# A change to a kernel

A Trainium2 kernel in raw Bass. Each change is traced through the code before it is run; then its result is given, and at the end why.

## The inputs

From the reference program:

~~~python
kernel_name = 'mk_seq_postln_d2_jaxref_r4_d9ccb4'
~~~

The reference program's inputs, by name, type and shape:

~~~text
L0_attn_x: float32 [4, 512, 512]
L0_attn_W_qkv: float32 [512, 3072]
L0_attn_W_out: float32 [2048, 512]
L0_attn_s: float32 [1, 8, 4]
L0_ffn_lut: float32 [16]
L0_ffn_gate_idx: int32 [1376, 512]
L0_ffn_up_idx: int32 [1376, 512]
L0_ffn_down_idx: int32 [512, 1376]
L1_attn_W_Q: float32 [32, 512, 64]
L1_attn_W_K: float32 [8, 512, 64]
L1_attn_W_V: float32 [8, 512, 64]
L1_attn_W_O: float32 [8, 64, 512]
L1_ffn_w_gate_up: float32 [4096, 512]
L1_ffn_w_proj: float32 [512, 2048]
~~~

## The kernel

This version passes the check below. Parts that the changes do not touch are left out, as marked.

~~~python
import itertools
from contextlib import ExitStack
import concourse.bass as bass
from concourse import mybir
ALU = mybir.AluOpType
ACT = mybir.ActivationFunctionType
AX = mybir.AxisListType
F32 = mybir.dt.float32
F32R = mybir.dt.float32r
BF16 = mybir.dt.bfloat16
U16 = mybir.dt.uint16
I32 = mybir.dt.int32
P = 128
B, L, D = 4, 512, 512
KT = D // P
# ... lines 16 to 25 left out
INTER = 1376
IT = (INTER + P - 1) // P
LUT = 16
TW = 2 * KT * P + D
LUT_COLS = 2 * KT * INTER + IT * D
# ... lines 31 to 66 left out
FIRST_TILES = 3
LUT_CHUNKS_FIRST = -(-TW * FIRST_TILES // LC)
def lut_tiles(pairs, tile0):
    return [tuple(m[:] for m in tile0)] + [tuple(m[:, 0:TW] for m in pairs[it]) for it in range(1, FIRST_TILES)]
# ... lines 71 to 73 left out
UNITS = B * NKV
# ... lines 75 to 83 left out
def first_attention(s, pairs, tile0):
    nc = s.nc
    with ExitStack() as ctx:
# ... lines 87 to 184 left out
        tile_in = [sem(f"b_tile_in{i}") for i in range(FIRST_TILES)]
# ... lines 186 to 195 left out
        tiles = lut_tiles(pairs, tile0)
        norm, first_rows = s.norm, rows_of(s, 0)
        @block.sync
        def _(sp):
# ... lines 200 to 245 left out
            def load_tiles():
# ... lines 247 to 249 left out
                for it in range(FIRST_TILES):
                    sp.dma_start(tiles[it][1].bitcast(F32), lut_weights(s, it)).then_inc(tile_in[it], 16)
# ... lines 252 to 281 left out
        def _(pe):
            def turn_x(b, tiles=range(KT)):
                if tiles[0] == 0:
                    pe.wait_ge(x_in[b], 16)
                for kt in tiles:
# ... lines 287 to 314 left out
                                               spread[:, t, :, :].rearrange("p h d -> p (h d)"), s.ident[:])
                last.then_inc(rb_m, 1)
            def project_out(t, bank):
                tok = slice(P * t, P * (t + 1))
                mm3(nc, bank, [(o[0][:, p, tok], o[1][:, p, tok]) for p in range(NPAIR)],
                    [(wo[0][:, p, :], wo[1][:, p, :]) for p in range(NPAIR)]).then_inc(out_m, 1)
            def early_turn(g, b, st, before, this):
                u = B * g + b
                if st == 0 and this:
                    if before:
                        pe.wait_ge(o_norm, 2 * u - 1)
                    if b == 0 and before:
                        pe.wait_ge(raw_lo, 3 * g + 1)
                    project("q1", b, 0, 6)
                more = this and u + 1 < UNITS
                if st == 1 and more:
                    pe.wait_ge(rope_in, NBLOCK * u + 3)
                    if b == B - 1:
                        pe.wait_ge(raw_lo, 3 * g + 3)
                    project("kv", b + 1, 0, 4)
                if st == 2 and more:
                    project("kv", b + 1, 8, 12)
                if st == 3 and before:
                    if this:
                        pe.wait_ge(rope_in, NBLOCK * u + (4 if more else 3))
                    else:
# ... lines 341 to 348 stand in the diff
                    else:
                        pe.wait_ge(rope_in, NBLOCK * u + 4)
                    stand(s, pe)
                    transpose_v()
                if st == 5 and more:
                    project("q0", b + 1, 6, 12)
                if st in (6, 7) and before:
                    if this:
# ... lines 357 to 364 stand in the diff
                if st == 0 and this:
                    project("q1", b, 6, 12)
                if st == 1 and more:
                    project("kv", b + 1, 4, 8)
                if st == 4 and more:
                    pe.wait_ge(v_done, u + 2)
                    project("q0", b + 1, 0, 6)
                if st == 5 and before:
                    if more:
                        pe.wait_ge(rope_in, NBLOCK * u + 5)
                    elif this:
                        pe.wait_ge(o_norm, 2 * u)
                    if b == 1:
# ... lines 378 to 387 stand in the diff
                    else:
                        pe.wait_ge(rope_in, 5)
                    pe.wait_ge(spread_done, 2 * u + 1)
                    transpose_spread()
            def scores(g, b, st, before):
                u = B * g + b
                n = STEPS * u + st
                h, c = divmod(st, 2)
                if st == 0:
                    pe.wait_ge(stacked, 64 * (NBLOCK * u + 2))
                if st == 4:
                    pe.wait_ge(stacked, 64 * (NBLOCK * u + 3))
                if before or st >= 2:
                    pe.wait_ge(s_free, n - 1)
                banks = [2 * (st % 2) + i for i in range(2)]
                tiles = [2 * c + i for i in range(2)]
                for bank, t in zip(banks, tiles):
                    nc.tensor.matmul(s.S[:, bank, :], qs[:, h, P * t:P * (t + 1)], kh[:, b % 2, :],
                                     start=True, stop=False)
                for bank, t in zip(banks, tiles):
                    lo = max(0, t - 1) * P
                    nc.tensor.matmul(s.S[:, bank, lo:(t + 1) * P], ident_bf[:],
                                     window[:, 2 * P - ((t + 1) * P - lo):2 * P], start=False, stop=False)
                for bank, t in zip(banks, tiles):
                    last = nc.tensor.matmul(s.S[:, bank, :], qs[:, h, P * t:P * (t + 1)], kl[:, b % 2, :],
# ... lines 413 to 476 left out
        def _(pool):
# ... lines 478 to 484 left out
            def rope_rest(r, rows):
                pool.wait_ge(rope_hi, r + 1)
                nc.gpsimd.tensor_tensor(rope_l[rows, :], rope_x[rows, :], rope_h[rows, :].bitcast(F32),
                                        ALU.subtract).then_inc(rope_lo, 1)
# ... lines 489 to 502 left out
            def o_rest(pair, p):
                pool.wait_ge(o_hi, pair + 1)
                nc.gpsimd.tensor_tensor(o[1][:, p, :], o32[:], o[0][:, p, :].bitcast(F32),
                                        ALU.subtract).then_inc(o_lo, 1)
# ... lines 507 to 520 left out
            def weight_rest(count, part, whi, wlo):
                pool.wait_ge(raw_hi, count)
                nc.gpsimd.tensor_tensor(wlo, part, whi.bitcast(F32), ALU.subtract).then_inc(raw_lo, 1)
            def unit(g, b, before, this):
                u = B * g + b
                more = this and u + 1 < UNITS
                full, half = slice(0, P), slice(0, HD)
                for st in range(STEPS):
# ... lines 529 to 538 left out
                        spread_out(2 * u - 1)
                    if st == 1 and not this:
                        tile_rest(2)
                    if st == 1 and this:
                        for i in (1, 2):
                            candidate(u, i)
                            put_candidate(b, i)
                    if st == 2 and more and b == B - 1:
                        weight_rest(3 * g + 4, raw_w[:, :, W_REST], wq[0][:, :, W_REST], wq[1][:, :, W_REST])
                    if st == 3 and more:
                        rotate(NBLOCK * u + 3, half)
                    if st == 3 and this:
                        candidate(u, 3)
                        put_candidate(b, 3)
                    if st == 3 and more:
                        rope_rest(NBLOCK * u + 3, half)
                    if st == 4:
                        if before:
                            o_rest(2 * u - 1, 1)
                        if this:
                            candidate(u, 4)
                            put_candidate(b, 4)
                    if st == 5 and this:
                        denominators(2 * u, 0)
                        candidate(u, 5)
                        put_candidate(b, 5)
# ... lines 565 to 577 stand in the diff
                        candidate(u, 7)
                        put_candidate(b, 7)
                        if b == 0:
                            weight_rest(3 * g + 2, raw_o, wo[0][:], wo[1][:])
                        if not more:
                            tile_rest(1)
            def tile_rest(it):
                pool.wait_ge(tile_hi, it + 1)
                hi, lo = tiles[it]
                nc.gpsimd.tensor_tensor(lo, lo.bitcast(F32), hi.bitcast(F32), ALU.subtract).then_inc(tile_lo, 1)
            weight_rest(1, raw_w, wq[0][:], wq[1][:])
            pool.wait_ge(const_in, 16 * 5)
            rotate(0, slice(0, HD))
            rope_rest(0, slice(0, HD))
            pool.wait_ge(rope_lo, 1)
            for count in (rope_cos, rope_sin, rope_r, rope_lo):
                pool.sem_inc(count, 1)
            pool.wait_ge(lut_diff, 1)
            for b in range(B):
                unit(0, b, b > 0, True)
            for g in range(1, NKV):
                for b in range(B):
                    unit(g, b, True, True)
            unit(NKV, 0, True, False)
        @block.scalar
        def _(act):
# ... lines 604 to 658 left out
            def weight_split(count, part, whi):
                act.wait_ge(raw_in, 16 * count)
                nc.scalar.copy(whi, part).then_inc(raw_hi, 1)
            def unit(g, b, before, this):
                u = B * g + b
                more = this and u + 1 < UNITS
                full, half = slice(0, P), slice(0, HD)
                for st in range(STEPS):
                    late = this if st >= 5 else before
                    if this if st >= 1 else before:
                        negated_maximum(g, b, st)
                    if st % 2 and late:
                        if before or st > 5:
                            low_half(g, b, st)
                        else:
                            low_half_first(g, b, st)
                    if this if st >= 3 else before:
                        j = STEPS * u + st - 3
                        for i in range(2):
                            act.wait_ge(t_ready, 2 * j + 1 + i)
                            nc.scalar.copy(pT[0][:, i, :], s.T[:, i, :]).then_inc(t_hi, 1)
                    if st == 0 and before:
                        o_split(2 * u - 2, 0)
                    if st == 2 and more:
                        rope_evacuate(NBLOCK * u + 3, None)
                    if st == 4 and before:
                        o_split(2 * u - 1, 1)
                    if st == 5 and more:
                        rope_evacuate(NBLOCK * u + 4, u + 2)
# ... lines 688 to 697 stand in the diff
                        continue
                    if st == 0:
# ... lines 700 to 707 stand in the diff
                        rope_split(NBLOCK * u + 4, full)
                    if st == 7 and b == 0:
                        if before:
                            act.wait_ge(out_m, QT * u)
                        weight_split(2 * g + 2, raw_o, wo[0][:])
                    if st == 5 and b == 2 and g + 1 < NKV:
                        act.wait_ge(rope_m, NBLOCK * u + 5)
                        weight_split(2 * g + 3, raw_w[:, :, W_FIRST], wq[0][:, :, W_FIRST])
                    if st == 1 and b == B - 1 and g + 1 < NKV:
                        act.wait_ge(rope_m, NBLOCK * u + 3)
                        weight_split(2 * g + 3, raw_w[:, :, W_REST], wq[0][:, :, W_REST])
            def tile_split(it):
                act.wait_ge(tile_in[it], 16)
                hi, lo = tiles[it]
                nc.scalar.copy(hi, lo.bitcast(F32)).then_inc(tile_hi, 1)
            def turned_high(b, which=range(KT)):
                for kt in which:
                    n = KT * b + kt
                    act.wait_ge(xt_ready, n + 1)
                    nc.scalar.copy(xT_hi[kt][:, L * b:L * (b + 1)], turn_banks[n % nturn]).then_inc(xt_hi, 1)
            turned_high(0, (0, 1))
            weight_split(1, raw_w, wq[0][:])
            turned_high(0, (2, 3))
            act.wait_ge(const_in, 16 * 5)
            nc.scalar.copy(window[:], rope_x[:, 0:2 * P]).then_inc(window_cast, 1)
            nc.scalar.copy(ident_bf[:], s.ident[:]).then_inc(window_cast, 1)
# ... lines 734 to 752 left out
        def _(dve):
# ... lines 754 to 794 left out
                nc.vector.tensor_tensor(xt, xt, bank, ALU.add).then_inc(x_added, 1)
            def rope_swap(r, rows):
                dve.wait_ge(rope_in, r + 1)
                stand(s, dve)
                nc.vector.stream_shuffle(rope_s[rows, :], rope_x[rows, :], SWAP16).then_inc(rope_sh, 1)
            def v_split(v_index, par):
                dve.wait_ge(v_m, v_index + 1)
                mv = s.M[:, 0:QT * HD].rearrange("p (t d) -> p t d", t=QT)
                nc.vector.tensor_copy(v[:, par, :, 0:HD], mv).then_inc(v_hi, 1)
                dve.wait_ge(v_hi, v_index + 1)
                nc.vector.tensor_tensor(v[:, par, :, HD:P], mv, v[:, par, :, 0:HD].bitcast(F32),
                                        ALU.subtract).then_inc(v_done, 1)
            def unit(g, b, before, this):
                u = B * g + b
                more = this and u + 1 < UNITS
                full, half = slice(0, P), slice(0, HD)
                for st in range(STEPS):
                    if st % 2 and (this if st >= 5 else before):
                        add_halves(g, b, st)
                    if st == 4 and more:
                        v_split(u + 1, (b + 1) % 2)
                    if this if st >= 3 else before:
                        for i in range(2):
                            dve.wait_ge(t_hi, 2 * (STEPS * u + st - 3) + 1 + i)
                            nc.vector.tensor_tensor(pT[1][:, i, :], s.T[:, i, :], pT[0][:, i, :].bitcast(F32),
                                                    ALU.subtract).then_inc(t_lo, 1)
# ... lines 821 to 832 stand in the diff
                        if before:
                            dve.wait_ge(nm_ready, STEPS * u)
                            stand(s, dve)
                        nc.vector.tensor_scalar(nsink_g[:], sink[:, bass.ds(GQ * g, GQ)], -1.0, None,
                                                ALU.mult).then_inc(sink_done, 1)
                    if st == 1 and before:
                        reciprocals(2 * u - 1)
                    if st == 5 and this:
# ... lines 841 to 848 stand in the diff
                        select(u - 1, 6)
                    if st == 0 and this:
                        rope_swap(NBLOCK * u + 2, full)
# ... lines 852 to 859 stand in the diff
                    if st == 1:
                        take_bit(1)
                    if st == 2:
                        if more:
                            rope_swap(NBLOCK * u + 3, half)
                        select(u, 1)
                    if st == 3:
                        take_bit(2)
                    if st == 4:
                        select(u, 2)
                        take_bit(3)
                    if st == 5:
                        if more:
                            rope_swap(NBLOCK * u + 4, full)
                        select(u, 3)
                    if st == 6:
                        select(u, 4)
                    if st == 7:
                        select(u, 5)
                        if more:
                            take_bit0(u + 1, b + 1)
            def x_first(t):
                return s.x[:, t, :]
            def turned_low(b, which=range(KT)):
                for kt in which:
                    n = KT * b + kt
                    cols = slice(L * b, L * (b + 1))
                    dve.wait_ge(xt_hi, n + 1)
                    nc.vector.tensor_tensor(xT_lo[kt][:, cols], turn_banks[n % nturn], xT_hi[kt][:, cols].bitcast(F32),
                                            ALU.subtract).then_inc(xt_lo, 1)
# ... lines 890 to 904 left out
            nc.vector.tensor_tensor(first_l, first_x, first_h.bitcast(F32), ALU.subtract).then_inc(first_lo, 1)
# ... lines 906 to 908 left out
            nc.vector.tensor_tensor(lut_step[:], ends[:, :, 1], ends[:, :, 0], ALU.subtract).then_inc(lut_diff, 1)
# ... lines 910 to 934 left out
def norm_stats(s, n, x_of, b, dve, half=None):
    nc = s.nc
    tiles = range(QT) if half is None else range(QT // 2 * half, QT // 2 * (half + 1))
    for t in tiles:
        nc.vector.bn_stats(n.stats[:, t, :], x_of(t)).then_inc(n.stats_done, 1)
    for t in tiles:
# ... lines 941 to 946 left out
def norm_apply(s, n, x_of, xn, b, dve, half=None):
    nc = s.nc
    if half != 1:
        dve.wait_ge(n.dev_done, b + 1)
        nc.vector.reciprocal(n.rstd[:], n.dev[:]).then_inc(n.rstd_done, 1)
        dve.wait_ge(n.rstd_done, b + 1)
    for t in range(QT) if half is None else range(QT // 2 * half, QT // 2 * (half + 1)):
        nc.vector.tensor_scalar(xn[:, t, :], x_of(t), n.mv[:, t, 0:1], n.rstd[:, t:t + 1],
                                ALU.subtract, ALU.mult).then_inc(n.xn_done, 1)
def norm_vector(s, n, x_of, xn, b, dve):
    norm_stats(s, n, x_of, b, dve)
    norm_apply(s, n, x_of, xn, b, dve)
NORM_IT = 3
def norm_between(s, n, xn, b, dve, step, x_of=None):
    x_of = x_of or (lambda t: s.x[:, QT * (b % B) + t, :])
    if step in (0, 1):
        norm_stats(s, n, x_of, b, dve, step)
    if step in (3, 4):
        norm_apply(s, n, x_of, xn, b, dve, step - 3)
def rows_of(s, b):
    return s.x[:, QT * (b % B):QT * (b % B + 1), :]
def norm_scalar(s, n, b, act):
    act.wait_ge(n.var_done, b + 1)
    s.nc.scalar.activation(n.dev[:], n.var[:], ACT.Sqrt).then_inc(n.dev_done, 1)
def transpose_tensor(s, n, xn, b, pe, tiles=range(KT)):
    nc = s.nc
    pe.wait_ge(n.xn_done, QT * b + QT)
    for kt in tiles:
        if kt >= 2:
            pe.wait_ge(n.t_lo, KT * b + kt - 1)
        for t in range(QT):
            last = nc.tensor.transpose(s.T[:, kt % 2, P * t:P * (t + 1)], xn[:, t, P * kt:P * (kt + 1)], s.ident[:])
        last.then_inc(n.t_ready, 1)
def transpose_scalar(s, n, xT, b, act, tiles=range(KT)):
    for kt in tiles:
        act.wait_ge(n.t_ready, KT * b + kt + 1)
        s.nc.scalar.copy(xT[0][:, kt, :], s.T[:, kt % 2, :]).then_inc(n.t_hi, 1)
def transpose_vector(s, n, xT, b, dve, tiles=range(KT)):
    for kt in tiles:
        dve.wait_ge(n.t_hi, KT * b + kt + 1)
# ... lines 987 to 995 stand in the diff
    return list(range(PIECES_FROM[n], PIECES_FROM[n + 1])) if 0 <= n < len(PIECES_PER) else []
WQ_PIECES = 8
WQ_COLS = KT * D // WQ_PIECES
def first_ffn(s, pairs, tile0, wq_sum):
    nc = s.nc
    spare = [[m[:, TW:] for m in pair] for pair in pairs[0:FIRST_TILES]]
    with ExitStack() as ctx:
        sb = lambda name, shape, dt=F32: ctx.enter_context(nc.sbuf_tensor(name, shape, dt))
        sem = lambda name: s.semaphore(name)
        n, xT = s.norm, s.xT
        rest = [sb(f"d_w_{m}", [P, LUT_COLS - FIRST_TILES * TW], F32R) for m in ("hi", "lo")]
        wq_part = sb("d_wq_part", [P, WQ_COLS])
        silu = sb("d_silu", [P, L])
        h = [[spare[1 + i][m] for i in range(2)] for m in range(2)]
        q_raw = [sb(f"d_q_raw{i}", [P, QP]) for i in range(4)]
        q_w = sb("d_q_w", [P, Q_SLOTS, QP], BF16)
        q_abs = sb("d_q_abs", [P, Q_SLOTS, QP], BF16)
        q_scale = sb("d_q_scale", [P, QP], BF16)
        q_t = sb("d_q_t", [P, 2, QP], BF16)
        blocks = sb("d_blocks", [P, P], BF16)
        w_in = [sem(f"d_w_in{i}") for i in range(IT - FIRST_TILES)]
        w_hi = sem("d_w_hi")
        w_lo = sem("d_w_lo")
        gate_ready = sem("d_gate_ready")
        up_ready = sem("d_up_ready")
# ... lines 1021 to 1027 left out
        blocks_cast = sem("d_blocks_cast")
# ... lines 1029 to 1041 left out
        tiles = lut_tiles(pairs, tile0)
        for it in range(FIRST_TILES, IT):
            c = TW * (it - FIRST_TILES)
            tiles.append(tuple(m[:, c:c + (2 * KT * width(it) + D)] for m in rest))
        @block.sync
        def _(sp):
            def load(it):
                sp.dma_start(tiles[it][1].bitcast(F32), lut_weights(s, it)).then_inc(w_in[it - FIRST_TILES], 16)
            sp.dma_start(q_raw[0][:, 0:P], s.blocks_d).then_inc(blocks_in, 16)
            s.clear_old(sp)
            sp.wait_ge(blocks_cast, 1)
# ... lines 1053 to 1062 left out
            for q in range(Q_PIECES):
                for it in range(FIRST_TILES, IT):
                    if pieces_of(0, it - FIRST_TILES)[1] == q:
# ... lines 1066 to 1073 left out
                i = (q - pieces_of(1, 0)[0]) // 2
                if q % 2 == 0 and 0 <= i < WQ_PIECES * (GQ - 1):
                    load_wq(i)
            for q in range(Q_PIECES - 3, Q_PIECES):
                store(q)
            for i in range(2):
                sp.wait_ge(q_out[i], 16 * (Q_PIECES // 2))
        @block.tensor
        def _(pe):
            def batch(b):
                def project(out, base, it):
                    w = width(it)
                    whi, wlo = tiles[it]
                    cols = [(base * KT + kt) * w for kt in range(KT)]
                    return mm3(nc, out, [(whi[:, c:c + w], wlo[:, c:c + w]) for c in cols],
                               [(xT[0][:, kt, :], xT[1][:, kt, :]) for kt in range(KT)])
                def finish(it):
                    whi, wlo = tiles[it]
                    k, c = width(it), 2 * KT * width(it)
                    pe.wait_ge(h_lo, IT * b + it + 1)
                    for t in range(QT):
                        tok = slice(P * t, P * (t + 1))
                        last = mm3(nc, s.S[:, t, :], [(h[0][it % 2][0:k, tok], h[1][it % 2][0:k, tok])],
                                   [(whi[0:k, c:c + D], wlo[0:k, c:c + D])], it == 0, it == IT - 1)
                    last.then_inc(down_done, 1)
                def sums(pieces):
# ... lines 1100 to 1105 stand in the diff
                pe.wait_ge(n.t_lo, KT * b + KT)
                for it in range(IT):
                    w = width(it)
                    pieces = pieces_of(b, it - 1)
                    if b == 0 and it >= FIRST_TILES:
                        pe.wait_ge(w_lo, it - FIRST_TILES + 1)
                    project(s.T[0:w, it % 2, :], 0, it).then_inc(gate_ready, 1)
                    sums(pieces[0:1])
                    pe.wait_ge(h_done, IT * b + it)
                    project(s.O[0:w, :], 1, it).then_inc(up_ready, 1)
                    sums(pieces[1:2])
                    if it == 1:
                        pe.wait_ge(x_added, QT * b)
                    if it == IT - 1:
                        pe.wait_ge(silu_done, IT * b + IT)
                        transpose_tensor(s, n, rows_of(s, b + 1), b + 1, pe, (0, 1))
                    if it >= 1:
                        finish(it - 1)
# ... lines 1124 to 1140 stand in the diff
                pool.wait_ge(wq_part_in, 16 * (i + 1))
                if i >= WQ_PIECES:
                    pool.wait_ge(wq_added, i)
                nc.gpsimd.tensor_tensor(wq_sum[:, cols], wq_sum[:, cols], wq_part[:], ALU.add).then_inc(wq_added, 1)
        @block.scalar
        def _(act):
            def weight_split(it):
                whi, wlo = tiles[it]
                act.wait_ge(w_in[it - FIRST_TILES], 16)
                nc.scalar.copy(whi, wlo.bitcast(F32)).then_inc(w_hi, 1)
            act.wait_ge(blocks_in, 16)
            nc.scalar.copy(blocks[:], q_raw[0][:, 0:P]).then_inc(blocks_cast, 1)
            def batch(b):
                for it in range(IT):
                    w = width(it)
                    act.wait_ge(gate_ready, IT * b + it + 1)
                    if IT * b + it > 0:
                        act.wait_ge(h_lo, IT * b + it)
                    nc.scalar.activation(silu[0:w, :], s.T[0:w, it % 2, :], ACT.Silu).then_inc(silu_done, 1)
                    act.wait_ge(h_done, IT * b + it + 1)
                    nc.scalar.copy(h[0][it % 2][0:w, :], silu[0:w, :]).then_inc(h_hi, 1)
                    if it == IT - 1:
                        transpose_scalar(s, n, xT, b + 1, act)
                    for q in pieces_of(b, it):
                        act.wait_ge(q_in[q % 4], 16 * (q // 4 + 1))
                        if q >= Q_SLOTS:
                            act.wait_ge(q_done, q - Q_SLOTS + 1)
                        nc.scalar.copy(q_w[:, q % Q_SLOTS, :], q_raw[q % 4][:])
# ... lines 1169 to 1181 stand in the diff
                                            ALU.mult, ALU.max).then_inc(q_scaled, 1)
                def quantise(q):
                    par = q % 2
                    a, t = q_abs[:, q % Q_SLOTS, :], q_t[:, par, :]
                    dve.wait_ge(q_scaled, q + 1)
                    if q >= 2:
                        dve.wait_ge(q_out[par], 16 * (q // 2))
                    nc.vector.scalar_tensor_tensor(t, q_scale[:], 0.5 + 2.0 ** -9, a,
                                                   ALU.mult, ALU.is_lt).then_inc(q_step, 1)
                    dve.wait_ge(q_step, 4 * q + 1)
                    nc.vector.tensor_tensor(t, t, q_scale[:], ALU.mult).then_inc(q_step, 1)
                    dve.wait_ge(q_step, 4 * q + 2)
                    nc.vector.tensor_tensor(t, t, a, ALU.subtract).then_inc(q_step, 1)
                    dve.wait_ge(q_step, 4 * q + 3)
                    nc.vector.tensor_tensor(t, t, a, ALU.add).then_inc(q_step, 1)
                    dve.wait_ge(q_step, 4 * q + 4)
                    nc.vector.scalar_tensor_tensor(t.bitcast(U16), q_w[:, q % Q_SLOTS, :].bitcast(U16), 0x8000, t.bitcast(U16),
                                                   ALU.bitwise_and, ALU.bitwise_or).then_inc(q_done, 1)
                for it in range(IT):
                    w = width(it)
                    pieces = pieces_of(b, it - 1)
                    for q in pieces[0:1]:
                        scale(q)
                        quantise(q)
                    dve.wait_ge(silu_done, IT * b + it + 1)
                    dve.wait_ge(up_ready, IT * b + it + 1)
                    nc.vector.tensor_tensor(silu[0:w, :], silu[0:w, :], s.O[0:w, :], ALU.mult).then_inc(h_done, 1)
                    for q in pieces[1:2]:
                        scale(q)
                    dve.wait_ge(h_hi, IT * b + it + 1)
                    nc.vector.tensor_tensor(h[1][it % 2][0:w, :], silu[0:w, :], h[0][it % 2][0:w, :].bitcast(F32),
                                            ALU.subtract).then_inc(h_lo, 1)
                    if it == IT - 1:
                        transpose_vector(s, n, xT, b + 1, dve, (0, 1))
                    for q in pieces[1:2]:
                        quantise(q)
# ... lines 1218 to 1224 stand in the diff
                    xt = s.x[:, QT * b + t, :]
                    nc.vector.tensor_tensor(xt, xt, s.S[:, t, :], ALU.add).then_inc(x_added, 1)
            for b in range(B):
                batch(b)
E_STEPS = 2 * NKV
E_ALL = B * E_STEPS
E_PAIRS = NKV // 2
E_SLOTS = 6
E_PROJECTIONS = {s: ("qkv"[s % 3], 1 + s // 3) for s in range(9)} | {11: ("q", 4), 12: ("k", 4), 13: ("v", 4)}
E_TURNED = {8: ("c", 0), 9: ("a", 1), 10: ("a", 3)}
E_OUTS = {9: 0, 10: 1, 14: 2, 15: 3}
def e_projection(n):
    if not 0 <= n < E_ALL or n % E_STEPS not in E_PROJECTIONS:
        return None
    name, j = E_PROJECTIONS[n % E_STEPS]
    g = E_PAIRS * (n // E_STEPS) + j
    return (name, g) if g < B * E_PAIRS else None
def e_turned(n, place):
    b, st = divmod(n, E_STEPS)
    if b >= B:
        return None
    if st == 9 and place == "c":
        return b + 1, 2
    at = E_TURNED.get(st)
    return (b + 1, at[1]) if at and at[0] == place else None
def e_out(n):
    b, st = divmod(n, E_STEPS)
# ... lines 1252 to 1255 left out
def second_attention(s, w, pool_of_rows):
    nc = s.nc
    with ExitStack() as ctx:
        sb = lambda name, shape, dt=F32: ctx.enter_context(nc.sbuf_tensor(name, shape, dt))
        sem = lambda name: s.semaphore(name)
        n_, xT = s.norm, s.xT
# ... lines 1262 to 1282 left out
        w_hi = sem("e_w_hi")
        w_lo = [sem(f"e_w_lo_{x}") for x in "qkvo"]
# ... lines 1285 to 1317 left out
        def _(sp):
# ... lines 1319 to 1328 left out
            sp.wait_ge(w_lo[1], 1)
# ... lines 1330 to 1343 left out
        def _(pe):
            freed = []
            def project(name, g, first, last, bank):
# ... lines 1347 to 1353 left out
                products = [(w[a][:, i, kt, cols], xT[x][:, kt, :]) for kt in range(KT) for a, x in ((0, 0), (0, 1), (1, 0))]
# ... lines 1355 to 1363 left out
            def turn_x(b, kt):
                pe.wait_ge(n_.xn_done, QT * (B + b + 1))
                pe.wait_ge(*freed.pop())
                for t in range(QT):
                    last = nc.tensor.transpose(s.M[:, P * t:P * (t + 1)], rows_of(s, b)[:, t, P * kt:P * (kt + 1)],
# ... lines 1369 to 1386 left out
            def project_out(b, t, bank):
                tok = slice(P * t, P * (t + 1))
                if b == 0:
                    pe.wait_ge(w_lo[3], 1)
# ... lines 1391 to 1394 left out
            def scores(n):
# ... lines 1396 to 1403 left out
                tiles = [(s.S[:, 2 * c + i, :], 2 * c + i) for i in range(2)]
                for bank, t in tiles:
# ... lines 1406 to 1408 left out
                for bank, t in tiles:
# ... lines 1410 to 1465 left out
            for name, bank in (("q", s.M[:]), ("k", s.O[:]), ("v", s.S[:, 3, :])):
                freed.clear()
                pe.wait_ge(w_lo["qkv".index(name)], 1)
# ... lines 1469 to 1476 left out
        def _(pool):
            def qk_rest(r):
                pool.wait_ge(qk_hi, r + 1)
                nc.gpsimd.tensor_tensor(lo[:], m32, hi[:].bitcast(F32), ALU.subtract).then_inc(qk_lo, 1)
# ... lines 1481 to 1486 left out
            def o_rest(g):
                pool.wait_ge(o_hi, g + 1)
                nc.gpsimd.tensor_tensor(o[1][:, g % E_SLOTS, :], o32[:, g % 2, :],
                                        o[0][:, g % E_SLOTS, :].bitcast(F32), ALU.subtract).then_inc(o_lo, 1)
# ... lines 1491 to 1501 left out
        def _(act):
# ... lines 1503 to 1518 left out
            def turned_high(b, kt, bank):
                act.wait_ge(n_.t_ready, KT * (B + b) + kt + 1)
                nc.scalar.copy(xT[0][:, kt, :], bank).then_inc(n_.t_hi, 1)
# ... lines 1522 to 1524 left out
            def exponentials(m):
# ... lines 1526 to 1531 left out
                if c == 0 and head < 2:
                    act.wait_ge(w_lo[2 if head else 3], 1)
# ... lines 1534 to 1553 left out
            def weight_split(i):
                act.wait_ge(w_in[i - 1], 16)
                nc.scalar.copy(w[0][:, i], probs[:, (i - 1) % 2]).then_inc(w_hi, 1)
            nc.scalar.copy(w[0][:, 0].rearrange("p k n -> p (k n)"), wq_sum[:]).then_inc(w_hi, 1)
# ... lines 1558 to 1585 left out
        def _(dve):
# ... lines 1587 to 1589 left out
            def turned_low(b, kt, bank):
                dve.wait_ge(n_.t_hi, KT * (B + b) + kt + 1)
                nc.vector.tensor_tensor(xT[1][:, kt, :], bank, xT[0][:, kt, :].bitcast(F32),
                                        ALU.subtract).then_inc(n_.t_lo, 1)
            def v_split(g):
# ... lines 1595 to 1600 left out
                nc.vector.tensor_tensor(v[:, g % 2, :, :, HD:P], mv, v[:, g % 2, :, :, 0:HD].bitcast(F32),
                                        ALU.subtract).then_inc(v_done, 1)
# ... lines 1603 to 1629 left out
            def norm(b, st):
                x_of = lambda t: rows_of(s, b)[:, t, :]
                if st in (0, 1):
                    norm_stats(s, n_, x_of, B + b, dve, st)
                if st in (4, 5):
                    norm_apply(s, n_, x_of, rows_of(s, b), B + b, dve, st - 4)
            def weight_rest(i):
                dve.wait_ge(w_hi, i + 1)
                nc.vector.tensor_tensor(w[1][:, i], probs[:, (i - 1) % 2], w[0][:, i].bitcast(F32),
                                        ALU.subtract).then_inc(w_lo[i], 1)
            dve.wait_ge(w_hi, 1)
            nc.vector.tensor_tensor(w[1][:, 0].rearrange("p k n -> p (k n)"), wq_sum[:],
                                    w[0][:, 0].rearrange("p k n -> p (k n)").bitcast(F32), ALU.subtract).then_inc(w_lo[0], 1)
# ... lines 1643 to 1647 left out
            weight_rest(1)
            weight_rest(2)
            v_split(0)
            weight_rest(3)
            dve.wait_ge(consts, 5)
            for n in range(E_ALL + 4):
# ... lines 1654 to 1656 left out
                if 0 <= n - 3 < E_ALL:
                    for i in range(2):
                        dve.wait_ge(t_hi, 2 * (n - 3) + 1 + i)
                        nc.vector.tensor_tensor(pT[1][:, i, :], s.T[:, i, :], pT[0][:, i, :].bitcast(F32),
                                                ALU.subtract).then_inc(t_lo, 1)
# ... lines 1662 to 1675 left out
                if b < B:
                    norm(b + 1, st)
# ... lines 1678 to 1680 left out
def last_ffn(s, w):
    nc = s.nc
    with ExitStack() as ctx:
        sb = lambda name, shape, dt=F32: ctx.enter_context(nc.sbuf_tensor(name, shape, dt))
        sem = lambda name: ctx.enter_context(nc.semaphore(name))
        n, xT = s.norm, s.xT
# ... lines 1687 to 1732 left out
        def _(pe):
            def batch(b, after):
                def project(out, col):
                    for kt in range(KT):
                        lhs = w[:, col + P * kt:col + P * (kt + 1)]
                        nc.tensor.matmul(out, lhs, xT[0][:, kt, :], start=kt == 0, stop=False)
                        last = nc.tensor.matmul(out, lhs, xT[1][:, kt, :], start=False, stop=kt == KT - 1)
# ... lines 1740 to 1750 left out
                for it in range(HT):
# ... lines 1752 to 1758 left out
                    if after and it == HT - 1:
                        pe.wait_ge(silu_done, HT * b + HT)
                        transpose_tensor(s, n, rows_of(s, b + 1), 2 * B + b + 1, pe, (0, 1))
                    if it >= 1:
                        finish(it - 1)
                if after:
                    transpose_tensor(s, n, rows_of(s, b + 1), 2 * B + b + 1, pe, (2, 3))
# ... lines 1766 to 1794 left out
        def _(act):
# ... lines 1796 to 1798 left out
            def batch(b, before, after):
                for it in range(HT):
# ... lines 1801 to 1806 left out
                    if it == NORM_IT + 1:
# ... lines 1808 to 1811 left out
                if after:
                    transpose_scalar(s, n, xT, 2 * B + b + 1, act)
# ... lines 1814 to 1823 left out
        def _(dve):
            nc.vector.memset(ones[:], 1.0).then_inc(ones_done, 1)
            def batch(b, before, after):
                for it in range(HT):
# ... lines 1828 to 1833 left out
                    nc.vector.tensor_tensor(h[1][:, it % 2, :], h32[:, it % 2, :], h[0][:, it % 2, :].bitcast(F32),
                                            ALU.subtract).then_inc(h_lo, 1)
                    if after:
                        norm_between(s, n, rows_of(s, b + 1), 2 * B + b + 1, dve, it - NORM_IT)
                    if before:
                        norm_between(s, n2, y, b - 1, dve, it - NORM_IT, lambda t: y[:, t, :])
                if after:
                    transpose_vector(s, n, xT, 2 * B + b + 1, dve)
# ... lines 1842 to 1858 left out
def build(nc, a, out):
    with ExitStack() as ctx:
# ... lines 1861 to 1870 left out
        s.S = ctx.enter_context(nc.psum_tensor("S", [P, QT, L], F32))
# ... lines 1872 to 1876 left out
        with ExitStack() as kept:
            pair = lambda c, name, cols: [c.enter_context(nc.sbuf_tensor(f"{name}_{m}", [P, cols], F32R))
                                          for m in ("hi", "lo")]
            s.norm = Norm(nc, kept, "x")
            turned = pair(kept, "xT_0", KT * L)
            s.xT = [m[:].rearrange("p (k n) -> p k n", k=KT) for m in turned]
            with ExitStack() as inner:
                s.wq_sum = wq_sum = inner.enter_context(nc.sbuf_tensor("wq_sum", [P, KT * D], F32))
                with ExitStack() as c:
                    pairs = [turned] + [pair(c, f"xT_{kt}", B * L) for kt in range(1, FIRST_TILES)]
# ... lines 1887 to 1900 left out
def _lay_out(i):
# ... lines 1902 to 1915 left out
    down = np.zeros((IT * P, D), np.int32)
    down[0:INTER] = i["L0_ffn_down_idx"].T
    parts = []
    for it in range(IT):
# ... lines 1920 to 1925 left out
    tiles = lambda m: m.reshape(KT, P, -1).transpose(1, 0, 2)
    wq = i["L1_attn_W_Q"].reshape(NKV, GQ, D, HD).transpose(1, 2, 0, 3).reshape(GQ, D, NKV * HD)
    a["w_q"] = np.stack([tiles(m) for m in wq])
    for name, of in (("w_k", "L1_attn_W_K"), ("w_v", "L1_attn_W_V")):
        a[name] = tiles(i[of].transpose(1, 0, 2).reshape(D, NKV * HD))
    a["w_o"] = tiles(i["L1_attn_W_O"].reshape(NKV * HD, D))
    gu = tiles(i["L1_ffn_w_gate_up"].T).reshape(P, KT, 2, HT, P).transpose(0, 3, 2, 1, 4).reshape(P, HT, -1)
# ... lines 1933 to 1959 left out
~~~

## The check

Each version is built for the chip and then run in the instruction-level simulator with its race detector on. The run must end, and the outputs must be finite and agree with the reference within bounds. A version can fail by a data race, a semaphore race, a deadlock, NaN or inf, wrong values, a read of memory that it has not written, or a refusal by the build. The simulator fills memory that was never written with NaN and refuses most reads of bytes that still belong to an earlier tile. The race detector takes semaphore waits and drains, with what follows from them, as order. Queue order serves between TensorE's matmuls and transposes, except in the row-tile case below; on another engine it does not order a compute instruction's write after an earlier compute instruction's read, whatever the distance. It also counts as data races, when nothing orders them, two engines on one PSUM bank and 32-partition quadrant, reads included; two matmuls from different row tiles of one tiling mode into one bank and quadrant; and two Pool instructions in which different Q7 cores both read or both write the same 16 partitions, the cores being counted from each operand's start partition. A wait on an engine's compute instruction covers its earlier compute instructions. Most reads of SBUF or PSUM bytes last written under another tensor's name are refused, padding included.

## Change 1, to the kernel above

~~~diff
--- before.py
+++ after.py
@@ -341,8 +341,6 @@
                         pe.wait_ge(o_norm, 2 * u - 1)
                     pe.wait_ge(spread_done, 2 * u)
                     transpose_spread()
-                if st == 3 and not this:
-                    transpose_tensor(s, norm, first_rows, 0, pe, (0, 1))
                 if st == 4 and more:
                     if before:
                         pe.wait_ge(o_norm, 2 * u)
@@ -357,8 +355,6 @@
                         pe.wait_ge(x_added, QT * (u - 1) + (1 if st == 6 else 3))
                     t = {6: 1, 7: 3}[st]
                     project_out(t, s.M[:] if this else s.S[:, t, :])
-                if st == 6 and not this:
-                    transpose_tensor(s, norm, first_rows, 0, pe, (2, 3))
             def late_turn(g, b, st, before, this):
                 u = B * g + b
                 more = this and u + 1 < UNITS
@@ -378,10 +374,14 @@
                         pe.wait_ge(raw_lo, 3 * g + 2)
                     pe.wait_ge(o_lo, 2 * u)
                     project_out(0, s.M[:] if this else s.S[:, 0, :])
+                    if not this:
+                        transpose_tensor(s, norm, first_rows, 0, pe, (0, 1))
                 if st == 6 and before:
                     if this:
                         pe.wait_ge(x_added, QT * (u - 1) + 2)
                     project_out(2, s.M[:] if this else s.S[:, 2, :])
+                    if not this:
+                        transpose_tensor(s, norm, first_rows, 0, pe, (2, 3))
                 if st == 7 and this:
                     if before:
                         pe.wait_ge(x_added, QT * u)
@@ -565,13 +565,13 @@
                         spread_out(2 * u)
                         if more:
                             rotate(NBLOCK * u + 4, full)
-                        else:
-                            tile_rest(0)
                     if st == 6 and this:
                         if more:
                             rope_rest(NBLOCK * u + 4, full)
                         candidate(u, 6)
                         put_candidate(b, 6)
+                        if not more:
+                            tile_rest(0)
                         if b == 2 and g + 1 < NKV:
                             weight_rest(3 * g + 3, raw_w[:, :, W_FIRST], wq[0][:, :, W_FIRST], wq[1][:, :, W_FIRST])
                     if st == 7 and this:
@@ -688,10 +688,9 @@
                     if this if st >= 1 else before:
                         exponentials(g, b, st, before)
                     if not this:
-                        if st == 0:
+                        if st == 1:
                             norm_scalar(s, norm, 0, act)
-                            tile_split(2)
-                        if st == 3:
+                        if st == 5:
                             transpose_scalar(s, norm, s.xT, 0, act, (0, 1))
                         if st == 6:
                             transpose_scalar(s, norm, s.xT, 0, act, (2, 3))
@@ -700,8 +699,8 @@
                         rope_evacuate(NBLOCK * u + 2, None)
                     if st == 1:
                         rope_split(NBLOCK * u + 2, full)
-                    if st in (4, 6) and not more:
-                        tile_split(st // 2 - 2)
+                    if st >= 5 and not more:
+                        tile_split(st - 5)
                     if st == 3 and more:
                         rope_split(NBLOCK * u + 3, half)
                     if st == 6 and more:
@@ -821,12 +820,10 @@
                     if st == 3 and before:
                         normalise(2 * u - 1)
                     if st == 3 and not this:
-                        transpose_vector(s, norm, s.xT, 0, dve, (0, 1))
+                        norm_apply(s, norm, x_first, first_rows, 0, dve, 1)
                     if st in (6, 7) and before:
                         t = {6: 1, 7: 3}[st]
                         add_output(u - 1, b - 1, t, s.M[:] if this else s.S[:, t, :])
-                    if st == 6 and not this:
-                        transpose_vector(s, norm, s.xT, 0, dve, (2, 3))
                     if this:
                         maximum(g, b, st)
                     if st == 0 and b == 0 and this:
@@ -841,8 +838,12 @@
                         reciprocals(2 * u)
                     if st == 5 and before:
                         add_output(u - 1, b - 1, 0, s.M[:] if this else s.S[:, 0, :])
+                        if not this:
+                            transpose_vector(s, norm, s.xT, 0, dve, (0, 1))
                     if st == 6 and before:
                         add_output(u - 1, b - 1, 2, s.M[:] if this else s.S[:, 2, :])
+                        if not this:
+                            transpose_vector(s, norm, s.xT, 0, dve, (2, 3))
                     if st == 7 and this:
                         normalise(2 * u)
                     if st == 0 and before:
@@ -852,8 +853,8 @@
                     if st == 0 and before:
                         select(u - 1, 7)
                     if not this:
-                        if st in (1, 2):
-                            norm_apply(s, norm, x_first, first_rows, 0, dve, st - 1)
+                        if st == 2:
+                            norm_apply(s, norm, x_first, first_rows, 0, dve, 0)
                         continue
                     if st in (2, 3) and not more:
                         norm_stats(s, norm, x_first, 0, dve, st - 2)
@@ -987,9 +988,10 @@
         s.nc.vector.tensor_tensor(xT[1][:, kt, :], s.T[:, kt % 2, :], xT[0][:, kt, :].bitcast(F32),
                                   ALU.subtract).then_inc(n.t_lo, 1)
 Q_SLOTS = 3
-THREE = (1, 5, 8)
+FIRST_NORM = {0: 0, 1: 1, 8: 3, 9: 4}
+THREE = (1, 4, 7, 9)
 D_QUIET = 2
-PIECES_PER = [2 + (n % IT in THREE) for n in range(B * IT - D_QUIET)]
+PIECES_PER = [2 + (n >= IT and n % IT in THREE) for n in range(B * IT - D_QUIET)]
 PIECES_FROM = [0] + list(itertools.accumulate(PIECES_PER))
 def pieces_of(b, it):
     n = IT * b + it
@@ -1100,6 +1102,8 @@
                     for q in pieces:
                         if q > 0:
                             pe.wait_ge(q_scaled, q)
+                        else:
+                            pe.wait_ge(blocks_cast, 1)
                         pe.wait_ge(q_cast, q + 1)
                         nc.tensor.matmul(s.M[:, 0:QP], blocks[:], q_abs[:, q % Q_SLOTS, :],
                                          start=True, stop=True).then_inc(q_sum, 1)
@@ -1124,17 +1128,10 @@
                     sums(pieces[2:])
                 transpose_tensor(s, n, rows_of(s, b + 1), b + 1, pe, (2, 3))
                 finish(IT - 1)
-            pe.wait_ge(blocks_cast, 1)
             for b in range(B):
                 batch(b)
         @block.gpsimd
         def _(pool):
-            def weight_rest(it):
-                whi, wlo = tiles[it]
-                pool.wait_ge(w_hi, it - FIRST_TILES + 1)
-                nc.gpsimd.tensor_tensor(wlo, wlo.bitcast(F32), whi.bitcast(F32), ALU.subtract).then_inc(w_lo, 1)
-            for it in range(FIRST_TILES, IT):
-                weight_rest(it)
             pool.wait_ge(wq_in, 16)
             for i in range(WQ_PIECES * (GQ - 1)):
                 cols = slice(WQ_COLS * (i % WQ_PIECES), WQ_COLS * (i % WQ_PIECES + 1))
@@ -1169,13 +1166,17 @@
                         nc.scalar.activation(q_abs[:, q % Q_SLOTS, :], q_raw[q % 4][:], ACT.Abs).then_inc(q_cast, 1)
                     if b == 0 and FIRST_TILES <= it + 2 < IT:
                         weight_split(it + 2)
-                    if it == NORM_IT + 1:
+                    if it == (NORM_IT + 1 if b else 2):
                         norm_scalar(s, n, b + 1, act)
             for b in range(B):
                 batch(b)
         @block.vector
         def _(dve):
             def batch(b):
+                def weight_rest(it):
+                    whi, wlo = tiles[it]
+                    dve.wait_ge(w_hi, it - FIRST_TILES + 1)
+                    nc.vector.tensor_tensor(wlo, wlo.bitcast(F32), whi.bitcast(F32), ALU.subtract).then_inc(w_lo, 1)
                 def scale(q):
                     dve.wait_ge(q_sum, q + 1)
                     nc.vector.tensor_scalar(q_scale[:], s.M[:, 0:QP], 1.0 / GROUP, QUANT_MIN,
@@ -1218,7 +1219,12 @@
                     for q in pieces[2:]:
                         scale(q)
                         quantise(q)
-                    norm_between(s, n, rows_of(s, b + 1), b + 1, dve, it - NORM_IT)
+                    if b == 0:
+                        if FIRST_TILES <= it + 2 < IT:
+                            weight_rest(it + 2)
+                        norm_between(s, n, rows_of(s, 1), 1, dve, FIRST_NORM.get(it))
+                    else:
+                        norm_between(s, n, rows_of(s, b + 1), b + 1, dve, it - NORM_IT)
                 transpose_vector(s, n, xT, b + 1, dve, (2, 3))
                 dve.wait_ge(down_done, IT * b + IT)
                 for t in range(QT):
~~~

### Trace

1. Hunks in order.
- 341, 357, 378: in the final unit (`not this`) the PE transposes of `first_rows` into `s.T` move to st 5 and st 6, after `project_out(0)` and `project_out(2)`.
- 565: Pool `tile_rest(0)` moves from st 5 to st 6 of the last real unit.
- 688, 700: ACT runs `norm_scalar` at st 1 and `transpose_scalar` at 5 and 6. `tile_split` 0, 1, 2 run at st 5, 6, 7 of the last real unit.
- 821, 841, 852: DVE runs `norm_apply` halves at st 2 and 3, and `transpose_vector` at 5 and 6 after `add_output`.
- 987: adds `FIRST_NORM`, a new `THREE`, and a new `PIECES_PER`.
- 1100, 1124: the `blocks_cast` wait moves into `sums`, and the Pool `weight_rest` block goes.
- 1169: `norm_scalar` runs at it 2 for b = 0.
- 1176, 1218: DVE gains `weight_rest(it + 2)` on `w_hi`/`w_lo`, and batch 0 takes its norm steps from `FIRST_NORM`.

2. Tail of the first attention: can the moved transposes block? With b = 0, PE at st 5 issues `project_out(0)`, then waits `xn_done >= 4`. DVE supplies two increments at st 2 and two at st 3. Half 0 waits `dev_done >= 1`, which ACT gives at st 1. PE gives `t_ready` 1, 2; ACT at st 5 gives `t_hi` 1, 2; DVE at st 5 first does `add_output` 0, whose matmuls precede the transposes on PE, then gives `t_lo` 1, 2. PE at st 6 needs `t_lo` 1 for kt = 2 and 2 for kt = 3. No cycle appears in this chain.

3. Is `s.T` still being read when the transposes overwrite it? Its last attention readers are at st 2: the ACT copy gives `t_hi`, which DVE waits on before its own read. DVE's half 1 comes at st 3, and PE waits on that through `xn_done`. A wait on an engine's compute instruction covers its earlier compute instructions, so both readers are ordered. `project_out` uses `s.S[:, t, :]` here, which is another tensor.

4. Half 1 of `norm_apply` has no wait of its own on `rstd`. Half 0 ran `dve.wait_ge(n.rstd_done, b + 1)` earlier on the same engine, so that wait stands.

5. Tiles: ACT gives `tile_hi` 1, 2, 3 at st 5, 6, 7. Pool waits for 1 at st 6, 2 at st 7 and 3 at st 1 of the final unit. Each wait is on an earlier step. Tile 2's split comes earlier than before, but `act.wait_ge(tile_in[it], 16)` still guards it, and its DMA is issued directly behind tile 1's, which was already waited for in this unit. The gating lines 247 to 249 are left out.

6. The moved `weight_rest`: IT = 1503 // 128 = 11. In batch 0, ACT splits tile it + 2 for it = 1..8, which is tiles 3..10. DVE takes the same tiles after `dve.wait_ge(w_hi, it - FIRST_TILES + 1)`, giving `w_lo` 1..8. PE at it 3 wants `w_lo >= 1`, given at DVE it 1; at it 10 it wants 8, given at DVE it 8. DVE may read and write SBUF fp32 and float32r tiles, as Pool did. Nothing else is left waiting on Pool's `weight_rest`.

7. Norm of batch 1: stats run at it 0 and 1, `norm_scalar` at it 2, and applies at 8 and 9. PE's `transpose_tensor` at it 10 needs `xn_done >= 8`, so it is met. `FIRST_NORM.get(it)` yields None elsewhere, and `None in (0, 1)` is false, so nothing runs there.

8. `blocks_cast`: the first matmul reading `blocks` is q = 0, and its else branch waits. Later q follow it on PE.

9. Piece counts. `range(B * IT - D_QUIET)` is range(42), so n = 0..41.
Old extras, with n % 11 in (1, 5, 8): n = 1, 5, 8, 12, 16, 19, 23, 27, 30, 34, 38, 41. That is 12, and 84 + 12 = 96 pieces.
New extras, with n >= 11 and n % 11 in (1, 4, 7, 9): n = 12, 15, 18, 20, 23, 26, 29, 31, 34, 37, 40. The next would be n = 42, outside the range. That is 11, and 84 + 11 = 95 pieces.
`PIECES_FROM[-1]` is therefore 95, and the last list, `pieces_of(3, 8)`, is n = 41 with two pieces, 93 and 94. n = 42 and 43 give empty lists.

10. Is `Q_PIECES` 96? Its definition is left out, so it must be resolved from the passing code. There ACT ran q = 0..95 with `act.wait_ge(q_in[q % 4], 16 * (q // 4 + 1))`, which needs a load of each of the 96 pieces. The SP loop and final `store(q)` calls cover exactly `range(Q_PIECES)`. More than 96 would leave stores with no quantised piece, and fewer would leave ACT without its load. `sp.wait_ge(q_out[i], 16 * (Q_PIECES // 2))` on both parities also suits an even number. The printed lines that build `PIECES_PER` do not define `Q_PIECES`, and 95 equal pieces of an unchanged tensor would not replace 96 unless `QP` changed, which the diff does not show. So it stays 96.

11. Follow piece 95. ACT never casts it, PE never sums it, and DVE never quantises it. `q_done` ends at 95. SP's last loop, `for q in range(Q_PIECES - 3, Q_PIECES): store(q)`, reaches store(95). The body of `store` is left out. It has to wait for the quantised piece, because `q_t` is written by DVE and the Trainium skill's DMA page gives a DMA no order against an engine but a semaphore. That wait wants the 96th `q_done`, which no instruction gives. SP stands there, and the block never ends. If `store` somehow did not wait, piece 95 of the output would be wrong or a race instead.

12. Does the weight loading or the wq stream stop sooner? `pieces_of(0, it - 3)[1]` is 1, 3, ..., 15 for tiles 3..10, always from an iteration before use. `pieces_of(1, 0)[0]` is now 22; even q = 22..68 give i = 0..23, so all 24 `load_wq` calls remain. Nothing hangs earlier there.

13. Weighing: the attention tail, the `w_lo` transfer and the norm schedule all close. The finding is the piece total, 95 against 96, and it is schedule independent. SP should be left waiting for a piece that no engine processes, so the forecast is a hang in `first_ffn`. The remaining doubt is the hidden definition of `Q_PIECES` and the hidden body of `store`.

Verdict before the run: it deadlocks (chance of passing: 4 in 100).

### Result

The version deadlocked.

~~~text
DeadlockException: Deadlock detected!
simulate(): machine quiescent with 5 timeline(s) still parked — deadlock:
  Core 0: SP is stuck at I-21393 (EventSemaphore, just before kernel.py:1058): d_q_done (Sem202) is 95 and must be >= 96. Everything found on this core that adds to it has run; DVE I-25783 (TensorScalarPtr, kernel.py:1199) is the last in program order.
  Core 0: DVE is stuck at I-25812 (EventSemaphore, just before kernel.py:1647): barrier_Pool_Activation_PE_DVE_SP_release (Sem97) is 0 and must be >= 1. PL I-25817 (EventSemaphore, just before kernel.py:1486) would add 4, but comes 1 instruction after I-25816, where PL is stuck; 2 more instructions would add to it.
  Core 0: ACT is stuck at I-25808 (EventSemaphore, just before kernel.py:1563): barrier_Pool_Activation_PE_DVE_SP_release (Sem97) is 0 and must be >= 1. PL I-25817 (EventSemaphore, just before kernel.py:1486) would add 4, but comes 1 instruction after I-25816, where PL is stuck; 2 more instructions would add to it.
  Core 0: PE is stuck at I-25810 (EventSemaphore, just before kernel.py:1362): barrier_Pool_Activation_PE_DVE_SP_release (Sem97) is 0 and must be >= 1. PL I-25817 (EventSemaphore, just before kernel.py:1486) would add 4, but comes 1 instruction after I-25816, where PL is stuck; 2 more instructions would add to it.
  ... the rest is left out
~~~

## Trying a fix

Steps 9 to 11 found it: SP's store of piece 95 waits for `d_q_done` 96, and DVE gives 95. A repair needs a twelfth extra piece; residue 8 reaches n = 41, where 9 reaches 42, and keeps batch 0 free of extras.

~~~diff
--- before.py
+++ after.py
@@ -990,5 +990,5 @@
 Q_SLOTS = 3
 FIRST_NORM = {0: 0, 1: 1, 8: 3, 9: 4}
-THREE = (1, 4, 7, 9)
+THREE = (1, 4, 7, 8)
 D_QUIET = 2
 PIECES_PER = [2 + (n >= IT and n % IT in THREE) for n in range(B * IT - D_QUIET)]
~~~

Extras now fall at n = 12, 15, 18, 19, 23, 26, 29, 30, 34, 37, 40 and 41: 84 + 12 = 96, so `q_done` reaches 96. Adjacent triples are new: ACT's third cast waits for the previous triple's last `q_done`, which DVE and PE reach without that cast. Batch 0's lists and `load_wq` stay unchanged. Left-out SP gating and a fault after this block are the remaining risks; a pass is likely. Chance of passing: 88 in 100.

The patched version passed the check.

The run confirms that 96 pieces go round and that the triples at it 7 and 8 do not block; it shows nothing for a chip, where the patched version was not run. The patch cures the fault and adds no wait. It gives up the spacing: in batches 1 and 2 the extra of residue 9 moves next to that of 7, and batch 3, where residue 9 gave none, gains one at n = 41, next to n = 40. That the stuck wait stands in `store` rests on left-out lines. No hunk was tested alone.

## Why change 1 failed

The rule comes from the code: `PIECES_PER` alone decides how many pieces `first_ffn` hands out, and that must equal `Q_PIECES`. Before the change, `(1, 5, 8)` over all 42 values of n met it with 12 extras. A chip would hang too (not run): no instruction supplies the missing increment, and the Trainium skill's page on debugging hangs lists an unsatisfiable semaphore wait as a cause.

The trace in hindsight. The forecast was right; steps 9 to 11 decided it.

Step 10 inferred `Q_PIECES` = 96 from the passing code, and step 11 guessed the wait in the left-out body of `store`. The message bears out the count and SP's wait, though it does not name `store`. Step 12's 24 loads lean on GQ, whose value is not printed, and step 5 leaves lines 247 to 249 open. The patched version keeps the other edits and passes, so it settles for the simulator the doubts about the attention tail, the tiles and the norm schedule.

To carry over. When a change edits the table that spreads a fixed number of pieces over loop trips, sum the table again, with the range's end and every added condition, and compare the total with the count that the loading and storing loop uses.
